# A change to a kernel

A Trainium2 kernel in Tile. Each change is traced through the code before it is run; then its result is given, and at the end why.

## The inputs

From the reference program:

~~~python
kernel_name = 'mk_gnn_preln_d1_gnn_r8_57709c'
_drawn_inputs = setup_inputs
def setup_inputs(seed: int=0):
    np.random.seed(seed)
    _w = jnp.asarray
    def _rec_inputs():
        import jax
        import jax.numpy as jnp
        _gk = jax.random.key(seed)
        x = -0.0003713 + 1 * jax.random.normal(jax.random.fold_in(_gk, 1), (12500, 128), jnp.float32)
        src = jax.random.randint(jax.random.fold_in(_gk, 2), (200000,), 0, 12500, jnp.int32)
        dst = jax.random.randint(jax.random.fold_in(_gk, 3), (200000,), 0, 12500, jnp.int32)
        _o = jnp.argsort(dst, stable=True)
        src = src[_o]
        dst = dst[_o]
        return (x, src, dst)
    x, src, dst = _rec_inputs()
    def _L0_gnn_setup():
        import jax, jax.numpy as jnp
        import numpy as np
        N, E, D, H = (12500, 75000, 128, 512)
        key = jax.random.key(seed)
        ks = jax.random.split(key, 9)
        s = 0.05
        return {'z': jax.random.normal(ks[0], (N, D), dtype=jnp.float32), 'edge_index': jax.random.randint(ks[1], (2, E), 0, N, dtype=jnp.int64), 'Wg': jax.random.normal(ks[2], (D, D), dtype=jnp.float32) * s, 'Ws': jax.random.normal(ks[3], (D, D), dtype=jnp.float32) * s, 'bg': jnp.zeros((D,), dtype=jnp.float32), 'W1': jax.random.normal(ks[4], (D, H), dtype=jnp.float32) * s, 'b1': jnp.zeros((H,), dtype=jnp.float32), 'W2': jax.random.normal(ks[5], (H, H), dtype=jnp.float32) * s, 'b2': jnp.zeros((H,), dtype=jnp.float32), 'W3': jax.random.normal(ks[6], (H, D), dtype=jnp.float32) * s, 'b3': jnp.zeros((D,), dtype=jnp.float32)}
    _L0_gnn_all = _L0_gnn_setup()
    _L0_gnn_in = {k: v for k, v in _L0_gnn_all.items() if k in ('Wg', 'Ws', 'bg', 'W1', 'b1', 'W2', 'b2', 'W3', 'b3')}
    del _L0_gnn_all
    return {'x': x, 'src': src, 'dst': dst, 'L0_gnn_Wg': _L0_gnn_in['Wg'], 'L0_gnn_Ws': _L0_gnn_in['Ws'], 'L0_gnn_bg': _L0_gnn_in['bg'], 'L0_gnn_W1': _L0_gnn_in['W1'], 'L0_gnn_b1': _L0_gnn_in['b1'], 'L0_gnn_W2': _L0_gnn_in['W2'], 'L0_gnn_b2': _L0_gnn_in['b2'], 'L0_gnn_W3': _L0_gnn_in['W3'], 'L0_gnn_b3': _L0_gnn_in['b3']}
def setup_inputs(seed=0):
    import zlib
    import numpy as np
    out = dict(_drawn_inputs(seed))
    spreads = {'L0_gnn_bg': (0.0, 0.1),
     'L0_gnn_b1': (0.0, 0.1),
     'L0_gnn_b2': (0.0, 0.1),
     'L0_gnn_b3': (0.0, 0.1)}
    factors = {}
    for name, (base, spread) in spreads.items():
        noise = np.random.default_rng([zlib.crc32(name.encode()), seed]).standard_normal(out[name].shape)
        drawn = base * np.exp(spread * noise) if base else spread * noise
        out[name] = jnp.asarray(drawn.astype(out[name].dtype))
    for name, factor in factors.items():
        out[name] = (out[name] * factor).astype(out[name].dtype)
    return out
~~~

## The kernel

This version passes the check below. Parts that the changes do not touch are left out, as marked.

~~~python
from contextlib import ExitStack
import concourse.bass as bass
import concourse.tile as tile
from concourse import mybir
from concourse._compat import with_exitstack
F32 = mybir.dt.float32
BF16 = mybir.dt.bfloat16
I32 = mybir.dt.int32
U8 = mybir.dt.uint8
AF = mybir.ActivationFunctionType
ALU = mybir.AluOpType
AX = mybir.AxisListType
PSUM = bass.MemoryType.PSUM
P = 128
EPS = 1e-5
CPR = 16
BLK = 512
PIECE = 10
GRP = 8
NRAW = 10
RAW0 = 256
STEP = 112
AHEAD = 26
LATE, SOON = 28, 14
LEAD = 24
QUICK = 1312
SPREAD = 8
BEHIND = 2
EVERY = 4
AT = 3
SHARES = 75, 90
FROM, ENDS = 30, (1480, 1540)
MARGIN = 28
SUMS_AT, BANK = 1 << 25, 2048
AHEAD_OF_USE = 2
EDGE_BANK = 7
TOGETHER = 4
LOADS = 16
TAB_AT = 17728
WINDOWS = ((0, 144), (1496, 88), (1536, 56), (1552, 40))
W_RAW = 160
W = 24
W_MAX = max(W_RAW, *(w for _, w in WINDOWS))
TILE_EVERY = 14
PAST = 255
MAY_BE_OFF = 240
SEEN = 656
TOLD = 14
EARLY, WINDOW_BUFS = 5, 6
NCOPY = 4
GPIECE = 16
GAHEAD = 3
def windowed(ctx, tc, x, src, dst, Wg, Ws, bg, W1, b1, W2, b2, W3, b3, out, flag):
    nc = tc.nc
    N, D = x.shape
    (E,) = src.shape
    H = W1.shape[1]
    HM = H // P
    NT = -(-N // P)
    NP = NT * P
    ROW = CPR * P
    NROW = -(-E // ROW)
    FULL = E // ROW
    REST = E - FULL * ROW
    NCH = -(-E // P)
    LAST = E - (NCH - 1) * P
    NCOL = NROW * CPR
# ... lines 68 to 71 left out
    def raw(c):
        return RAW0 <= c < RAW1 and (c - RAW0) % STEP < GRP
    def first(w, span=per):
        return (span - w) // 2
    def window(c):
        if raw(c):
            return per * (c - c % GRP) + first(W_RAW, per * GRP), W_RAW
        w = [w for c0, w in WINDOWS if c0 <= c][-1]
        return per * c + first(w), w
# ... lines 81 to 94 left out
    for c in slots:
        shares = [n / k * (c < end) for n, k, end in zip(SHARES, within, ENDS)]
        owed = [o + n for o, n in zip(owed, [*shares, 1 - sum(shares)])]
        kind = max(range(3), key=lambda k: owed[k])
# ... lines 99 to 101 left out
    apart = sum(lanes, [])
    blocks, n = [], 0
    for w in [BLK] * (N // BLK - 1) + [BLK // 2] + [P] * 2 + [P - 16]:
        blocks.append((n, w))
        n += w
    blocks.append((n, N - n))
    assert 0 < N - n <= P
    reach = [[] for _ in blocks]
    for c in range(NCH):
        lo, w = window(c)
        for b, (n, m) in enumerate(blocks):
            if lo < n + m and lo + w > n:
                reach[b].append(c)
    across = [[c for c in reach[b] if c in reach[b + 1]] for b in range(len(blocks) - 1)] + [[]]
    inside = [[c for c in cs if c not in across[b] and (b == 0 or c not in across[b - 1])] for b, cs in enumerate(reach)]
    assert all(sum(c in cs for cs in across + inside) == 1 for c in range(NCH))
    def edge_span(b):
        spans = [window(c) for c in across[b]]
        return min(lo for lo, _ in spans), max(lo + w for lo, w in spans)
    CYCLE = BLK // per
    evenly = [b for b in range(len(blocks) - 1) if (b + 1) * BLK == blocks[b + 1][0]]
    edge_from = min((c - CYCLE * b for b in evenly for c in across[b]), default=0)
    edge_long = max((c - CYCLE * b for b in evenly for c in across[b]), default=0) - edge_from + 1
    SPOTS = range(CPR, max(across[evenly[-1]]) // CPR * CPR + CPR)
    def origin(b, at_edge):
        if at_edge:
            return blocks[b + 1][0] - BLK // 2 if b in evenly else edge_span(b)[0]
        return blocks[b][0]
    for b, (n, m) in enumerate(blocks):
        for at_edge, cs in enumerate((inside[b], across[b])):
            for c in cs:
                if c in SPOTS and not raw(c):
                    assert at_edge == ((c - edge_from) % CYCLE < edge_long) and (not at_edge or b in evenly)
                    assert at_edge or n == b * BLK
    dram = ctx.enter_context(tc.tile_pool(name="dram", bufs=1, space=bass.MemoryType.DRAM))
    const = ctx.enter_context(tc.tile_pool(name="const", bufs=1))
    raws = ctx.enter_context(tc.tile_pool(name="raws", bufs=1))
    rows_in = ctx.enter_context(tc.tile_pool(name="rows_in", bufs=AHEAD))
    ps_c = ctx.enter_context(tc.tile_pool(name="ps_c", bufs=1, space=PSUM))
    ps_a = ctx.enter_context(tc.tile_pool(name="ps_a", bufs=2, space=PSUM))
    ps_m = ctx.enter_context(tc.tile_pool(name="ps_m", bufs=4, space=PSUM))
    ps_b = ctx.enter_context(tc.tile_pool(name="ps_b", bufs=1, space=PSUM))
    rsrc = const.tile([P, NRAW, GRP], I32, name="rsrc")
    rdst = const.tile([P, NRAW, GRP], I32, name="rdst")
# ... lines 146 to 149 left out
    setup = tc.tile_pool(name="setup", bufs=1)
    sp = setup.__enter__()
    jp = sp.tile([P, P], I32, name="jp")
    nc.gpsimd.iota(jp, pattern=[[1, P]], base=0, channel_multiplier=-1)
    lane_i = sp.tile([P, W_MAX], I32, name="lane_i")
    nc.gpsimd.iota(lane_i, pattern=[[1, W_MAX]], base=0, channel_multiplier=0)
    chunk_i = sp.tile([NROW, CPR], I32, name="chunk_i")
    nc.gpsimd.iota(chunk_i, pattern=[[1, CPR]], base=0, channel_multiplier=CPR)
    cycle_i = sp.tile([NROW, CPR], I32, name="cycle_i")
    nc.gpsimd.iota(cycle_i, pattern=[[1, CPR]], base=CYCLE - edge_from, channel_multiplier=CPR)
    raw_i = sp.tile([P, NRAW], I32, name="raw_i")
    nc.gpsimd.iota(raw_i, pattern=[[per * STEP, NRAW]], base=window(RAW0)[0], channel_multiplier=0)
    raw_rows = []
    for g in range(NRAW):
        t = raws.tile([P, GRP, D], F32, name=f"raw{g}")
# ... lines 165 to 170 left out
    ident = const.tile([P, P], F32, name="ident")
    nc.vector.tensor_scalar(ident, jp, 0.0, None, op0=ALU.is_equal)
    eps = const.tile([P, 1], F32, name="eps")
    nc.vector.memset(eps, EPS)
    shared = ps_c.tile([P, BLK], F32, name="shared")
# ... lines 176 to 178 left out
    nc.vector.tensor_copy(lane, lane_i)
    def flat(t):
        return t.rearrange("p a b -> p (a b)")
    htab = dram.tile([NP, D], F32, name="htab")
    bytes_at = dram.tile([ahead_of + NROW * ROW + past_end], U8, name="bytes_at")
    tab = const.tile([P, NP], F32, name="tab")
    scol = const.tile([P, NCOL], I32, name="scol")
    places = const.tile([NROW, CPR // EVERY, P], I32, name="places")
    dloc = const.tile([P, NCOL], F32, name="dloc")
    partner = const.tile([P, NROW, CPR // EVERY], F32, name="partner")
    OHS = 5
    oh_bufs = [const.tile([P, GRP, W], F32, name=f"oh{i}") for i in range(OHS)]
    near = const.tile([P, NRAW, GRP], F32, name="near")
    degs = const.tile([P, NT], F32, name="degs")
    found = const.tile([P, NT], F32, name="found")
    firsts = const.tile([NROW, CPR], F32, name="firsts")
    bases = const.tile([NROW, CPR], I32, name="bases")
    spots = const.tile([NROW, CPR], I32, name="spots")
    zeros = const.tile([P, P], BF16, name="zeros")
    nc.vector.memset(zeros, 0.0)
    begins = const.tile([1, NT], I32, name="begins")
    parity = const.tile([P, 2], F32, name="parity")
    for i in range(2):
        nc.vector.tensor_scalar(parity[:, i : i + 1], jp[:, :1], -1.0, float(i * P), op0=ALU.mult, op1=ALU.add)
    def spread(f, k):
        return f[:, :, None].to_broadcast([P, k, D])
    def centre(pool, xt, k, stats, bufs=2):
        nc.vector.tensor_reduce(stats[:, 0], xt, AX.X, ALU.add)
        nc.vector.scalar_tensor_tensor(xt, spread(stats[:, 0], k), -1.0 / D, xt, op0=ALU.mult, op1=ALU.add)
        sq = (pool.tile([P, PIECE, D], F32, name="sq") if bufs > 1 else pool.tile([P, GRP, W_RAW], F32, name="ohr", bufs=1)[:, :, :D])[:, :k]
        if bufs > 1:
            nc.scalar.activation(sq, xt, AF.Square)
        else:
            nc.vector.tensor_tensor(sq, xt, xt, op=ALU.mult)
        nc.vector.tensor_reduce(stats[:, 1], sq, AX.X, ALU.add)
    def factors(stats):
        nc.scalar.activation(stats[:, 1], stats[:, 1], AF.Sqrt, bias=eps, scale=1.0 / D)
        nc.vector.reciprocal(stats[:, 1], stats[:, 1])
    def scale(h, xt, k, stats):
        nc.vector.scalar_tensor_tensor(h, xt, 0.0, spread(stats[:, 1], k), op0=ALU.max, op1=ALU.mult)
    with tc.tile_pool(name="ln", bufs=2) as ln:
        def indices(name, a, pad, keep):
            r = sp.tile([NROW, ROW], I32, name="idx_raw")
# ... lines 222 to 233 left out
            else:
                r8 = sp.tile([NROW, ROW], U8, name="r8")
# ... lines 236 to 238 left out
                past = sp.tile([1, max(ahead_of, past_end)], U8, name="past")
# ... lines 240 to 242 left out
            rf = sp.tile([NROW, ROW], F32, name="idx_f")
            nc.vector.tensor_copy(rf, r)
            if name == "dst":
                by_chunk = rf.rearrange("r (q p) -> r q p", p=P)
                nc.vector.tensor_copy(firsts, by_chunk[:, :, 0])
                base = sp.tile([NROW, CPR], F32, name="base")
                nc.vector.tensor_tensor(base, firsts, lo, op=ALU.max)
                nc.vector.tensor_tensor(base, base, hi, op=ALU.min)
                nc.vector.tensor_copy(bases, base)
                in_bank = []
                for shift, span, add in (
                    (BLK, 2 * BLK, SUMS_AT + BANK), (BLK // 2, BLK, SUMS_AT + EDGE_BANK * BANK)
                ):
                    i = sp.tile([NROW, CPR], I32, name=f"in_bank{len(in_bank)}")
                    nc.vector.tensor_scalar(i, base, float(shift), None, op0=ALU.add)
                    nc.vector.tensor_scalar(i, i, span - 1, None, op0=ALU.bitwise_and)
                    f = sp.tile([NROW, CPR], F32, name=f"in_bank_f{len(in_bank)}")
# ... lines 260 to 263 left out
                at_edge = sp.tile([NROW, CPR], F32, name="at_edge")
# ... lines 265 to 268 left out
                nc.vector.tensor_tensor(
                    by_chunk, by_chunk, base[:, :, None].to_broadcast([NROW, CPR, P]), op=ALU.subtract
                )
            for q0 in range(0, CPR, 4):
                p = ps_m.tile([P, 4, P], F32, name="pm")
                for q in range(4):
                    nc.tensor.transpose(p[:, q, :NROW], rf[:, (q0 + q) * P : (q0 + q + 1) * P], ident[:NROW, :NROW])
                keep(q0, p[:, :, :NROW].rearrange("p q r -> p r q"))
            if name == "dst":
                firsts_of = sp.tile([NROW, CPR // EVERY, P], F32, name="firsts_of")
                nc.vector.memset(firsts_of[:, :, : P // 2], -1.0)
                nc.vector.tensor_copy(firsts_of[:, :, P // 2 :], by_chunk[:, AT::EVERY, : P // 2])
                p = ps_m.tile([P, 4, P], F32, name="pm")
                for q in range(CPR // EVERY):
                    nc.tensor.transpose(p[:, q, :NROW], firsts_of[:, q, :], ident[:NROW, :NROW])
                nc.vector.tensor_copy(partner, p[:, : CPR // EVERY, :NROW].rearrange("p q r -> p r q"))
        def by_row(t):
            return t.rearrange("p (r q) -> p r q", q=CPR)
        def keep_src(q0, p):
            nc.vector.tensor_copy(by_row(scol)[:, :, q0 : q0 + 4], p)
        def keep_dst(q0, p):
            nc.vector.tensor_copy(by_row(dloc)[:, :, q0 : q0 + 4], p)
        pieces = [(0, 4), (4, PIECE - 4)] + [(t, min(PIECE, NT - t)) for t in range(PIECE, NT, PIECE)]
        for i, (t0, k) in enumerate(pieces):
            xt = ln.tile([P, PIECE, D], F32, name="xt", bufs=3)
            whole = min(N - t0 * P, k * P) // P
            rest = min(N - t0 * P, k * P) - whole * P
            if rest:
                nc.vector.memset(xt[:, whole, :], 0.0)
            nc.sync.dma_start(xt[:, :whole, :], x[t0 * P : (t0 + whole) * P, :].rearrange("(t p) d -> p t d", p=P))
            if rest:
                nc.sync.dma_start(xt[:rest, whole, :], x[(t0 + whole) * P : N, :])
            if i == 1:
                indices("src", src, 0, keep_src)
            stats = ps_a.tile([P, BLK], F32, name="agg")[:, : 2 * k].rearrange("p (s t) -> p s t", s=2)
# ... lines 304 to 306 left out
            h = ln.tile([P, PIECE, D], F32, name="h", bufs=2)
            scale(h[:, :k], xt, k, stats)
            nc.sync.dma_start(htab[t0 * P : (t0 + k) * P, :].rearrange("(t p) d -> p t d", p=P), h[:, :k])
            for a in range(0, k, 4):
                n = min(4, k - a)
                p = ps_m.tile([P, 4, P], F32, name="pm")
                for t in range(n):
                    nc.tensor.transpose(p[:, t, :], h[:, a + t, :], ident)
                nc.scalar.copy(tab[:, (t0 + a) * P : (t0 + a + n) * P], p[:, :n, :].rearrange("p t n -> p (t n)"))
        number = sp.tile([NROW, CPR], F32, name="number")
        nc.vector.tensor_copy(number, chunk_i)
        lo, hi, more = (sp.tile([NROW, CPR], F32, name=n) for n in ("lo", "hi", "more"))
# ... lines 319 to 325 left out
        nc.vector.tensor_scalar(lo, lo, 0.0, None, op0=ALU.max)
        nc.vector.tensor_scalar(hi, hi, float(N - W), None, op0=ALU.min)
        indices("dst", dst, pad_dst, keep_dst)
        steps = dloc[:, RAW0:RAW1].rearrange("p (u k) -> p u k", k=STEP)
        nc.vector.tensor_copy(near, steps[:, :, :GRP])
        nc.vector.tensor_tensor(
            steps[:, :, :GRP], rdst, raw_i[:, :, None].to_broadcast([P, NRAW, GRP]), op=ALU.subtract
        )
    setup.__exit__(None, None, None)
    wg = const.tile([P, D], F32, name="wg")
    nc.scalar.dma_start(wg, Wg)
    ws = const.tile([P, D], F32, name="ws")
    nc.scalar.dma_start(ws, Ws)
    w1 = const.tile([P, H], F32, name="w1")
    nc.scalar.dma_start(w1, W1)
    w2 = const.tile([P, HM, H], F32, name="w2")
    nc.scalar.dma_start(w2, W2.rearrange("(k p) f -> p k f", p=P))
    w3 = const.tile([P, HM, D], F32, name="w3")
    nc.scalar.dma_start(w3, W3.rearrange("(k p) f -> p k f", p=P))
    bgc = const.tile([P, 1], F32, name="bgc")
    nc.scalar.dma_start(bgc, bg.rearrange("(p o) -> p o", o=1))
    b1c = const.tile([P, HM], F32, name="b1c")
    b2c = const.tile([P, HM], F32, name="b2c")
    for m in range(HM):
        nc.scalar.dma_start(b1c[:, m : m + 1], b1[m * P : (m + 1) * P].rearrange("(p o) -> p o", o=1))
        nc.scalar.dma_start(b2c[:, m : m + 1], b2[m * P : (m + 1) * P].rearrange("(p o) -> p o", o=1))
    b3c = const.tile([P, 1], F32, name="b3c")
    nc.scalar.dma_start(b3c, b3.rearrange("(p o) -> p o", o=1))
    first_only = const.tile([P, 2], F32, name="first_only")
    nc.vector.memset(first_only[:, :1], -1.0)
    nc.vector.memset(first_only[:, 1:], 0.0)
    both_first = const.tile([P, 2], F32, name="both_first")
    nc.vector.memset(both_first[:, :1], 1.0)
    nc.vector.memset(both_first[:, 1:], 0.0)
    ident_ones = const.tile([P, 1], F32, name="ident_ones")
    nc.vector.memset(ident_ones, 1.0)
    ed = ctx.enter_context(tc.tile_pool(name="ed", bufs=3))
    ml = ctx.enter_context(tc.tile_pool(name="ml", bufs=2))
    rows_t, ohs, acc = {}, {}, {}
    class pe:
        def matmul(*a, **k):
            tc.keep_in_program_order(nc.tensor.matmul(*a, **k))
        def transpose(*a, **k):
            tc.keep_in_program_order(nc.tensor.transpose(*a, **k))
    def sp_dma(*a):
        tc.keep_in_program_order(nc.sync.dma_start(*a))
    def gather(c):
        r = rows_in.tile([P, D], F32, name="rows")
        nc.gpsimd.indirect_dma_start(
            out=r, out_offset=None, in_=htab,
            in_offset=bass.IndirectOffsetOnAxis(ap=scol[:, c : c + 1], axis=0),
        )
        rows_t[c] = r
    def offsets(lane, c, p0):
        r, q = divmod(c, CPR)
        kind = (mybir.EngineType.Activation, mybir.EngineType.DVE)[lane]
        loads, vs = nc.values_load_multi_w_load_instructions(
            places[r : r + 1, q // EVERY, p0 : p0 + LOADS], engines=[kind], min_val=TAB_AT,
            max_val=TAB_AT + (N - 1) * 4,
            skip_runtime_bounds_check_because="src holds rows of x, as the indirect DMAs take it to",
        )
        for ld in loads:
            if lane and last:
                tc.add_manual_dep(
# ... lines 390 to 396 left out
    def two(lane, c, p0):
        by_pair = columns[c].rearrange("p (t i) -> p i t", t=2)
        at_v = dict(offsets(lane, c, p0))
        for p in range(p0, p0 + LOADS, 2):
            a, b = (tab[:, bass.ds((at_v[q] - TAB_AT) // 4, 1)] for q in (p, p + 1))
            yield p, by_pair[:, p // 2], a, b
    def column_copies():
        for c in lanes[0]:
            columns[c] = ed.tile([P, P], F32, name="cols1", bufs=4)
            for p0 in range(0, P, LOADS):
                for p, to, a, b in two(0, c, p0):
                    act.activation(to, both_first, AF.Identity, bias=b, scale=a)
                    if (p + 2) % TOGETHER == 0:
                        yield
    def column_pairs():
        for c in lanes[1]:
            columns[c] = ed.tile([P, P], F32, name="cols2", bufs=6)
            for p0 in range(0, P, LOADS):
                for p, to, a, b in two(1, c, p0):
                    last[:] = [tc.keep_in_program_order(nc.vector.scalar_tensor_tensor(
                        to, first_only, a, b.to_broadcast([P, 2]), op0=ALU.mult, op1=ALU.subtract
                    ))]
                yield
    def turn(c):
        pt, both = ps_m.tile([P, 4, P], F32, name="pm"), columns.pop(c)
        pe.transpose(pt[:, 0, :], both, ident)
        r = ed.tile([P, D], F32, name="turned", bufs=6)
        act.activation(r, pt[:, 0, :], AF.Copy, scale=-1.0 if c in lanes[0] else 1.0)
        rows_t[c] = r
    class act:
        def activation(*a, **k):
            tc.keep_in_program_order(nc.scalar.activation(*a, **k))
        def copy(*a):
            tc.keep_in_program_order(nc.scalar.copy(*a))
    def raw_stats(i):
        return stats_raw[:, :, i * GRP : (i + 1) * GRP]
    def raw_scaled(i):
        h = raw_rows[i]
        scale(h, h, GRP, raw_stats(i))
        for j in range(GRP):
            rows_t[RAW0 + i * STEP + j] = h[:, j]
    nearby, newest = {}, []
    def onehot(g):
        k = min(GRP, NCH - g * GRP)
        is_raw = raw(g * GRP)
        w = W_RAW if is_raw else W
        oh = ed.tile([P, GRP, W_RAW], F32, name="ohr", bufs=1) if is_raw else oh_bufs[g % OHS]
        newest[:] = [nc.vector.tensor_tensor(
            oh[:, :k, :w], lane[:, None, :w].to_broadcast([P, k, w]),
            dloc[:, g * GRP : g * GRP + k][:, :, None].to_broadcast([P, k, w]), op=ALU.is_equal,
        )]
        for c in range(g * GRP, g * GRP + k):
            if c in lanes[0] or c in lanes[1]:
                r, q = divmod(c, CPR)
                nc.vector.scalar_tensor_tensor(
                    oh[:, c % GRP, :W], lane[:, :W], partner[:, r, q // EVERY : q // EVERY + 1], oh[:, c % GRP, :W],
# ... lines 453 to 455 left out
    def told_begins():
        less = flat(ed.tile([P, GRP, W_RAW], F32, name="ohr", bufs=1)).bitcast(U8)
        less = less[:NROW, : NT * CPR].rearrange("r (t q) -> r t q", q=CPR)
        nc.vector.scalar_tensor_tensor(
            less, firsts[:, None, :].to_broadcast([NROW, NT, CPR]), 1.0 / P,
            lane[:NROW, :NT, None].to_broadcast([NROW, NT, CPR]), op0=ALU.mult, op1=ALU.is_lt,
        )
        many = degs[:NROW, :]
        nc.vector.tensor_reduce(many, less, AX.X, ALU.add)
        p = flat(ps_m.tile([P, 4, P], F32, name="pm"))
        pe.matmul(p[:1, :NT], ident_ones[:NROW], many, start=True, stop=True)
        nc.vector.tensor_scalar(begins, p[:1, :NT], float(P), float(ahead_of - P - MAY_BE_OFF), op0=ALU.mult, op1=ALU.add)
    told = {}
    def seen(t):
# ... lines 470 to 478 left out
        w = ed.tile([P, SEEN], U8, name="nearby", bufs=WINDOW_BUFS)
        at_v = bytes_at[bass.ds(told.pop(t), (P - 1) * each + SEEN)]
        sp_dma(w, bass.AP(tensor=at_v.tensor, offset=at_v.offset, ap=[[each, P], [1, SEEN]]))
        nearby[t] = w
    def tallied(t):
# ... lines 484 to 487 left out
        if newest:
            tc.add_manual_dep(
# ... lines 490 to 496 left out
    def checked():
# ... lines 498 to 501 left out
        ext = const.tile([P, 2, k], F32, name="ext")
        nc.vector.memset(ext, 0.0)
        for i, (part, w) in enumerate(parts):
# ... lines 505 to 510 left out
        worst = const.tile([P, 2], F32, name="worst")
# ... lines 512 to 514 left out
    def outside(worst):
        k = N - (NT - 1) * P
        nc.vector.tensor_reduce(worst[:, 1:], found[:, : NT - 1], AX.X, ALU.add)
        nc.vector.tensor_tensor(worst[:k, 1:], worst[:k, 1:], found[:k, NT - 1 :], op=ALU.add)
        p = flat(ps_m.tile([P, 4, P], F32, name="pm"))
        pe.matmul(p[:1, :2], ident_ones, worst, start=True, stop=True)
        missed = const.tile([1, 1], F32, name="missed")
        nc.vector.tensor_scalar(missed, p[:1, 1:2], float(E), None, op0=ALU.not_equal)
        nc.vector.tensor_tensor(flag, p[:1, :1], missed, op=ALU.max)
    rds = {}
    def count(b):
        n, m = blocks[b]
        t0, t1 = n // P, -(-(n + m) // P)
        dg = flat(ps_m.tile([P, 4, P], F32, name="pm"))
        for t in range(t0, t1):
            pe.transpose(dg[:, (t - t0) * P : (t - t0 + 1) * P], degs[:, t : t + 1].to_broadcast([P, P]), ident)
        rd = ml.tile([P, BLK], F32, name="rd", bufs=2)
        act.copy(rd[:, :m], dg[:, n - t0 * P : n - t0 * P + m])
        rds[b] = rd
    edge = {}
    places_of = {}
    def fetch(c):
        r, q = divmod(c, CPR)
        k = next((i for i in range(q, CPR) if raw(r * CPR + i) or r * CPR + i == NCH), CPR)
        least, most = (SUMS_AT, SUMS_AT + 8 * BANK - 4) if c in SPOTS else (0, N - W)
        loads, vs = nc.values_load_multi_w_load_instructions(
            (spots if c in SPOTS else bases)[r : r + 1, q:k], engines=[mybir.EngineType.PE], min_val=least, max_val=most,
            skip_runtime_bounds_check_because="brought between its ends on VectorE",
        )
        for ld in loads:
            tc.keep_in_program_order(ld)
        places_of.update(enumerate(vs, c))
    def fetch_ahead(c):
        for d in range(1, AHEAD_OF_USE + 1):
            if c + d < NCH and not raw(c + d) and c + d not in places_of:
                fetch(c + d)
                return
    def place(c, b, at_edge, a0, a1):
        o = origin(b, at_edge)
        lo, w = window(c)
        if raw(c):
            return slice(max(lo, a0) - o, min(lo + w, a1) - o), slice(max(lo, a0) - lo, min(lo + w, a1) - lo)
        if c not in places_of:
            fetch(c)
        most = min(lo + w, a1) - W
        least = min(max(lo, a0), most)
        at_v = places_of.pop(c)
        if c in SPOTS:
            first_at = SUMS_AT + BANK * (EDGE_BANK if at_edge else 2 - b % 2)
            at_v = at_v.with_bounds(
                min_val=first_at + 4 * (least - o), max_val=first_at + 4 * (most - o), guaranteed_mod_val=0, out_of_modulus=4
            )
            return bass.ds((at_v - first_at) // 4, W), slice(0, W)
        return bass.ds(at_v.with_bounds(min_val=least, max_val=most) - o, W), slice(0, W)
    def cleared(pool, name, w, at=0):
        t = pool.tile([P, BLK], F32, name=name)
        pe.matmul(
            t[:, at : at + w], zeros, zeros[:, :1].to_broadcast([P, w]), start=True, stop=False, skip_group_check=True
        )
        return t
    def add(c):
        rows, oh = rows_t.pop(c), ohs[c // GRP][:, c % GRP]
        b = min(b for b, cs in enumerate(reach) if c in cs)
        n, m = blocks[b]
        if c in across[b]:
            e0, e1 = edge_span(b)
            if c == across[b][0]:
                edge[b] = cleared(ps_b, "edge", e1 - e0, e0 - origin(b, True))
            to, of = place(c, b, True, e0, e1)
            pe.matmul(
                edge[b][:, to], rows, oh[:, of], start=False, stop=(c == across[b][-1]), skip_group_check=True
            )
            if c == across[b][-1]:
                sums = ed.tile([P, 288], F32, name="sums", bufs=4)
                e = e0 - origin(b, True)
                act.copy(sums[:, : e1 - e0], edge.pop(b)[:, e : e + e1 - e0])
                edges[b] = sums
            return
        if b not in acc:
            acc[b] = cleared(ps_a, "agg", m)
        to, of = place(c, b, False, n, n + m)
        pe.matmul(
            acc[b][:, to], rows, oh[:, of], start=False, stop=(c == inside[b][-1]), skip_group_check=True
        )
    edges = {}
    def merged(b, mT):
        n, m = blocks[b]
        rd = rds.pop(b)
        parts = []
        if inside[b]:
            spans = [window(c) for c in inside[b]]
            parts.append((max(min(lo for lo, _ in spans), n), min(max(lo + w for lo, w in spans), n + m), acc[b], n))
        for e in (b - 1, b):
            if e >= 0 and across[e]:
                e0, e1 = edge_span(e)
                parts.append((max(e0, n), min(e1, n + m), edges[e], e0))
        cuts = sorted({a for a0, a1, _, _ in parts for a in (a0, a1)})
        for a0, a1 in zip(cuts, cuts[1:]):
# ... lines 613 to 618 left out
            nc.vector.tensor_tensor(out, s, rd[:, a0 - n : a1 - n], op=ALU.mult)
    xss, stores = {}, []
    def own_part(b):
        n0, n = blocks[b]
        whole = n // P
        if n == BLK:
            xb = ml.tile([P, BLK // P, D], F32, name="xb")
        else:
            xb = ml.tile([P, -(-n // P), D], F32, name=f"xs{b}", bufs=1)
        if whole:
            sp_dma(xb[:, :whole, :], x[n0 : n0 + whole * P, :].rearrange("(t p) d -> p t d", p=P))
        if n > whole * P:
            sp_dma(xb[: n - whole * P, whole, :], x[n0 + whole * P : n0 + n, :])
        xss[b] = xb
    mTs, h0s, h1s, h2s, h3s = {}, {}, {}, {}, {}
    def costs(b):
        n = blocks[b][1]
        return n, 4 * (n / 2400 + 0.003), 0.5 + n / 1200 + (BEHIND if at < lanes[0][-1] else 0)
    def wide(b):
        return (P, 2) if blocks[b][1] <= P else (BLK, 1)
    def mean(b):
        n, mm, hop = costs(b)
        yield 0, 0
        size, bufs = wide(b)
        mTs[b] = ml.tile([P, size], F32, name=f"mT_{size}", bufs=bufs)
        merged(b, mTs[b])
    def part0(b):
        n, mm, hop = costs(b)
        n0 = blocks[b][0]
        yield mm, 0
        p0 = flat(ps_m.tile([P, 4, P], F32, name="pm"))
        pe.matmul(p0[:, :n], ws, tab[:, n0 : n0 + n], start=True, stop=False)
        yield mm, n / 90
        pe.matmul(p0[:, :n], wg, mTs.pop(b)[:, :n], start=False, stop=True)
        size, bufs = wide(b)
        h0s[b] = ml.tile([P, size], F32, name=f"h0_{size}", bufs=bufs)
        act.activation(h0s[b][:, :n], p0[:, :n], AF.Relu, bias=bgc)
    def part1(b, spread):
        n, mm, hop = costs(b)
        size, bufs = wide(b)
        h0, h1s[b] = h0s.pop(b), ml.tile([P, HM, size], F32, name=f"h1_{size}", bufs=bufs)
        for m in range(HM):
            if spread and m > 1:
                yield 0, 0
            yield mm, hop if m == 0 else 0
            p1 = flat(ps_m.tile([P, 4, P], F32, name="pm"))
            pe.matmul(p1[:, :n], w1[:, m * P : (m + 1) * P], h0[:, :n], start=True, stop=True)
            act.activation(h1s[b][:, m, :n], p1[:, :n], AF.Tanh, bias=b1c[:, m : m + 1])
    def part2(b):
        n, mm, hop = costs(b)
        size, bufs = wide(b)
        if n == BLK:
            own_part(b)
        h1, h2s[b] = h1s.pop(b), ml.tile([P, HM, size], F32, name=f"h2_{size}", bufs=bufs)
        for m in range(HM):
            p2 = flat(ps_m.tile([P, 4, P], F32, name="pm"))
            for kk in range(HM):
                yield mm, hop if m == 0 and kk == HM - 1 else 0
                pe.matmul(
                    p2[:, :n], w2[:, kk, m * P : (m + 1) * P], h1[:, kk, :n], start=(kk == 0), stop=(kk == HM - 1)
                )
            act.activation(h2s[b][:, m, :n], p2[:, :n], AF.Tanh, bias=b2c[:, m : m + 1])
    def part3(b):
        n, mm, hop = costs(b)
        h2 = h2s.pop(b)
        p3 = flat(ps_m.tile([P, 4, P], F32, name="pm"))
        for kk in range(HM):
            yield mm, hop if kk == HM - 1 else 0
            pe.matmul(p3[:, :n], w3[:, kk, :], h2[:, kk, :n], start=(kk == 0), stop=(kk == HM - 1))
        size, bufs = wide(b)
        h3s[b] = ml.tile([P, size], F32, name=f"h3_{size}", bufs=bufs)
        act.activation(h3s[b][:, :n], p3[:, :n], AF.Identity, bias=b3c)
    def part4(b):
        n0, (n, mm, hop) = blocks[b][0], costs(b)
        k, whole = -(-n // P), n // P
        rest = n - whole * P
        xb, h3 = xss.pop(b), h3s.pop(b)
        yield k * 0.25, hop
        po = ps_m.tile([P, BLK // P, P], F32, name="pm")
        for t in range(k):
            r = min(P, n - t * P)
            pe.matmul(po[:r, t, :], h3[:, t * P : t * P + r], ident, start=True, stop=True, skip_group_check=True)
        o = ml.tile([P, BLK // P, D], F32, name="o")
        if whole:
            nc.vector.tensor_tensor(o[:, :whole], po[:, :whole], xb[:, :whole], op=ALU.add)
            stores.append((at, out[n0 : n0 + whole * P, :].rearrange("(t p) d -> p t d", p=P), o[:, :whole, :]))
        if rest:
            nc.vector.tensor_tensor(o[:rest, whole], po[:rest, whole], xb[:rest, whole], op=ALU.add)
            stores.append((at, out[n0 + whole * P : n0 + n, :], o[:rest, whole, :]))
    def one_by_one(*parts):
        for part in parts:
            yield from part()
    def layers(b, prev, older):
        part = lambda f, *a: lambda: f(*a)
        of = lambda block, *parts: [] if block is None else [part(f, block) for f in parts]
        if reach[b][-1] + LEAD < QUICK:
            return one_by_one(
                part(mean, b), *of(older, part3), part(part0, b), *of(prev, part2), *of(older, part4),
                part(part1, b, True),
            )
        return one_by_one(
            *of(older, part3), *of(prev, part2), *of(older, part4), *of(prev, part3, part4),
            part(mean, b), part(part0, b), part(part1, b, False), *of(b, part2, part3, part4),
        )
    order = [c for c in range(NCH) if not raw(c) and c not in apart]
    def load_times(lane):
        use = [sum(o < c for o in order) for c in lanes[lane]]
        if not use:
            return
        step = (use[-1] - use[0]) // max(1, len(use) - 1)
        use = [max(FROM - 46 + MARGIN, use[0] - step), *use]
        some = LOADS if lane else TOGETHER
        for i in range(len(lanes[lane])):
            for k in range(P // some):
                yield max(FROM - 30, use[i] + (use[i + 1] - use[i]) * k * some // P - (MARGIN + GRP if lane else MARGIN))
    loading = [
        (loads, list(load_times(i))) for i, loads in enumerate((column_copies(), column_pairs()))
# ... lines 736 to 740 left out
    def store(upto):
        while stores and stores[0][0] <= upto:
            sp_dma(*stores.pop(0)[1:])
    def soonest():
        two = work[: 2 if len(work) > 1 and work[1][3] < work[0][3] and work[0][4] else 1]
        return min(two, key=lambda w: max(w[2], now), default=None)
    def go_on(w):
        nonlocal now
        if w:
            now = max(now, w[2]) + w[1]
            w[1:4] = *next(w[0], (None, 0)), w[3] + 1
            w[2] += now
            if w[1] is None:
                work.remove(w)
# ... lines 755 to 760 left out
    for c in range(NCH):
        g = c // GRP
        at = c
        store(c - (SOON if c >= QUICK else LATE))
        if c % GRP == 0 and g + 2 < ngrp:
            onehot(g + 2)
# ... lines 767 to 774 left out
        if c % (GRP // 2) == 0 and g + 2 < ngrp:
            copies, times = loading[1]
            while times and times[0] <= behind:
                times.pop(0)
                next(copies, 0)
        while c % GRP == GRP // 2 and counted < len(blocks) and reach[counted][-1] // GRP <= g + (c >= QUICK):
            count(counted)
            counted += 1
# ... lines 783 to 785 left out
        if not raw(c) and c not in apart:
            behind += 1
            copies, times = loading[0]
            while times and times[0] <= behind:
                times.pop(0)
                next(copies, 0)
            while turns and turns[0][0] <= behind:
                turn(turns.pop(0)[1])
        if c >= QUICK:
            there = 7.5 + 1.251 * (NRAW * GRP + order.index(c)) if c not in apart else 0
            if c == QUICK:
                now = there - SPREAD
# ... lines 798 to 800 left out
        add(c)
        lead = LEAD if c < QUICK else 2
        if done < len(blocks) and (c - lead if across[done] else c) >= reach[done][-1]:
            quick = reach[done][-1] + LEAD >= QUICK
            prev, older = (i if i >= 0 and reach[i][-1] + LEAD < QUICK else None for i in (done - 1, done - 2))
            older = None if quick and prev is None else older
            work.append([layers(done, prev, older), 0, 0, 0, quick and blocks[done][1] <= P])
            done += 1
        if c % TILE_EVERY == 1 and c // TILE_EVERY < NT:
# ... lines 810 to 814 left out
        if c < QUICK:
            if c % 2 == 0:
                go_on(work[0] if work else None)
                fetch_ahead(c)
        if c == QUICK:
            for b, (_, n) in enumerate(blocks):
                if n < BLK:
                    own_part(b)
    while soonest():
        go_on(soonest())
        store(NCH)
def general(ctx, tc, x, src, dst, Wg, Ws, bg, W1, b1, W2, b2, W3, b3, out):
    nc = tc.nc
    N, D = x.shape
    (E,) = src.shape
    H = W1.shape[1]
    HM = H // P
    assert D == P and H % P == 0
    NT = -(-N // P)
    NP = NT * P
    TAIL = N - (NT - 1) * P
    NR = NP + P
    ROW = CPR * P
    NROW = -(-E // ROW)
    FULL = E // ROW
    REST = E - FULL * ROW
    NGROUP = -(-E // (NCOPY * P))
    assert NROW <= P and NT <= P and TAIL < P and REST
    dram = ctx.enter_context(tc.tile_pool(name="g_dram", bufs=1, space=bass.MemoryType.DRAM))
    const = ctx.enter_context(tc.tile_pool(name="g_const", bufs=1))
    keep = ctx.enter_context(tc.tile_pool(name="g_keep", bufs=1))
    htab = dram.tile([NP, D], F32, name="htab")
    agg = [dram.tile([NR, D], F32, name=f"agg{j}") for j in range(NCOPY)]
    jp = const.tile([P, P], I32, name="jp")
    nc.gpsimd.iota(jp, pattern=[[1, P]], base=0, channel_multiplier=-1)
    ident = const.tile([P, P], F32, name="ident")
    nc.vector.tensor_scalar(ident, jp, 0.0, None, op0=ALU.is_equal)
    before = const.tile([P, P], F32, name="before")
    nc.vector.tensor_scalar(before, jp, 0.0, None, op0=ALU.is_lt)
    lane_i = const.tile([P, P], I32, name="lane_i")
    nc.gpsimd.iota(lane_i, pattern=[[1, P]], base=0, channel_multiplier=0)
    lane = const.tile([P, P], BF16, name="lane")
    nc.vector.tensor_copy(lane, lane_i)
    spare_i = const.tile([P, 1], I32, name="spare_i")
    nc.gpsimd.iota(spare_i, pattern=[[1, 1]], base=NP, channel_multiplier=1)
    spare = const.tile([P, 1], F32, name="spare")
    nc.vector.tensor_copy(spare, spare_i)
    eps = const.tile([P, 1], F32, name="eps")
# ... lines 863 to 865 left out
    for i, (t0, nt) in enumerate(pieces):
        xt = keep.tile([P, nt, D], F32, name=f"x{i}")
# ... lines 868 to 875 left out
    cols_pool = tc.tile_pool(name="g_cols", bufs=1)
    cols = cols_pool.__enter__()
    setup = tc.tile_pool(name="g_setup", bufs=1)
    sp = setup.__enter__()
    raw = {}
    for name, a, pad in (("src", src, 0), ("dst", dst, N)):
        r = sp.tile([NROW, ROW], I32, name=f"{name}_raw")
# ... lines 883 to 889 left out
    wg = const.tile([P, D], F32, name="wg")
    nc.scalar.dma_start(wg, Wg)
    ws = const.tile([P, D], F32, name="ws")
    nc.scalar.dma_start(ws, Ws)
    w1 = const.tile([P, H], F32, name="w1")
    nc.scalar.dma_start(w1, W1)
    w2 = const.tile([P, HM, H], F32, name="w2")
    nc.scalar.dma_start(w2, W2.rearrange("(k p) f -> p k f", p=P))
    w3 = const.tile([P, HM, D], F32, name="w3")
    nc.scalar.dma_start(w3, W3.rearrange("(k p) f -> p k f", p=P))
    bgc = const.tile([P, 1], F32, name="bgc")
    nc.scalar.dma_start(bgc, bg.rearrange("(p o) -> p o", o=1))
    b1c = const.tile([P, HM], F32, name="b1c")
    b2c = const.tile([P, HM], F32, name="b2c")
# ... lines 904 to 906 left out
    b3r = const.tile([P, D], F32, name="b3r")
    nc.scalar.dma_start(b3r, bass.AP(tensor=b3.tensor, offset=b3.offset, ap=[[0, P], [1, D]]))
    ZC = NR * D // P // 9
    zero = sp.tile([P, ZC], F32, name="zero")
    nc.gpsimd.memset(zero, 0.0)
    for j in range(NCOPY):
        flat = agg[j].rearrange("(p r) d -> p (r d)", p=P)
# ... lines 914 to 916 left out
    NCOL = NROW * CPR
    dcol = cols.tile([P, NROW, CPR], F32, name="dcol")
    scol = cols.tile([P, NROW, CPR], I32, name="scol")
    ps_tr = tc.tile_pool(name="g_ps_tr", bufs=2, space=PSUM)
    pst = ps_tr.__enter__()
    for name, col in (("src", scol), ("dst", dcol)):
        rf = sp.tile([NROW, ROW], F32, name=f"{name}_f", tag="rf")
        nc.vector.tensor_copy(rf, raw[name])
        for q0 in range(0, CPR, 4):
            p = pst.tile([P, 4, P], F32, name="tr")
# ... lines 927 to 931 left out
    to_spare = cols.tile([P, NCOL], F32, name="to_spare")
    nc.vector.tensor_scalar(to_spare, dcol, -1.0, spare, op0=ALU.mult, op1=ALU.add)
    dint = sp.tile([P, NCOL], I32, name="dint")
    nc.vector.tensor_copy(dint, dcol)
    part = sp.tile([P, NCOL], I32, name="part")
    nc.vector.tensor_scalar(part, dint, P - 1, None, op0=ALU.bitwise_and)
    dlow = cols.tile([P, NCOL], BF16, name="dlow")
    nc.vector.tensor_copy(dlow, part)
    part2 = sp.tile([P, NCOL], I32, name="part2", tag="part")
    nc.vector.tensor_scalar(part2, dint, 7, None, op0=ALU.logical_shift_right)
    dhigh = cols.tile([P, NCOL], BF16, name="dhigh")
    nc.vector.tensor_copy(dhigh, part2)
    hT = []
    with tc.tile_pool(name="g_ln", bufs=2) as ln:
        for i, (t0, nt) in enumerate(pieces):
            st = ln.tile([P, GPIECE, 6], F32, name="st")
            mv = ln.tile([P, GPIECE, 2], F32, name="mv")
# ... lines 949 to 951 left out
            rstd = ln.tile([P, GPIECE], F32, name="rstd")
            shift = ln.tile([P, GPIECE], F32, name="shift")
# ... lines 954 to 958 left out
            h = ln.tile([P, GPIECE, D], F32, name="h")
# ... lines 960 to 964 left out
            ht = keep.tile([P, nt * P], F32, name=f"hT{i}")
            for a in range(0, nt, 4):
                k = min(4, nt - a)
                p = pst.tile([P, 4, P], F32, name="tr")
# ... lines 969 to 977 left out
    rdeg = keep.tile([P, NT], F32, name="rdeg")
    G = NCOPY
    with (
        tc.tile_pool(name="g_ed", bufs=2) as ed,
        tc.tile_pool(name="g_ed_in", bufs=GAHEAD + 1) as ed_in,
        tc.tile_pool(name="g_ps_b", bufs=2, space=PSUM) as ps_b,
        tc.tile_pool(name="g_ps_s", bufs=2, space=PSUM) as ps_s,
        tc.tile_pool(name="g_ps_d", bufs=1, space=PSUM) as ps_d,
    ):
        deg = ps_d.tile([P, NT], F32, name="deg")
        def gather(g):
            rows = ed_in.tile([P, G, D], F32, name="rows")
            for j in range(G):
                c = g * G + j
                nc.gpsimd.indirect_dma_start(
                    out=rows[:, j, :], out_offset=None, in_=htab,
                    in_offset=bass.IndirectOffsetOnAxis(ap=scol[:, c : c + 1], axis=0),
                )
            return rows
        def add(g, rows):
            cs = slice(g * G, (g + 1) * G)
            across = ps_b.tile([P, G, P], F32, name="across")
# ... lines 1000 to 1002 left out
            same = ed.tile([P, G, P], F32, name="same")
# ... lines 1004 to 1006 left out
            dup = ed.tile([P, G, P], F32, name="dup")
            nc.vector.tensor_tensor(dup, same, before[:, None, :].to_broadcast([P, G, P]), op=ALU.mult)
            cnt = ed.tile([P, G], F32, name="cnt")
            nc.vector.tensor_reduce(cnt, dup, AX.X, ALU.add)
            off = ed.tile([P, G], F32, name="off")
            nc.vector.scalar_tensor_tensor(off, cnt, 0.0, to_spare[:, cs], op0=ALU.is_gt, op1=ALU.mult)
            idx = ed.tile([P, G], I32, name="idx", bufs=4)
            nc.vector.tensor_tensor(idx, off, dcol[:, cs], op=ALU.add)
            sums = ps_s.tile([P, G, D], F32, name="sums")
            for j in range(G):
                nc.tensor.matmul(sums[:, j, :], same[:, j, :], rows[:, j, :], start=True, stop=True)
            sums_sb = ed.tile([P, G, D], F32, name="sums_sb", bufs=4)
# ... lines 1019 to 1024 left out
            low = ed.tile([P, G, P], BF16, name="low")
# ... lines 1026 to 1029 left out
            high = ed.tile([P, G, NT], BF16, name="high")
# ... lines 1031 to 1047 left out
    with (
        tc.tile_pool(name="g_ml_in", bufs=3) as ml_in,
        tc.tile_pool(name="g_ml", bufs=2) as ml,
        tc.tile_pool(name="g_ps_t", bufs=2, space=PSUM) as ps_t,
        tc.tile_pool(name="g_ps_m", bufs=4, space=PSUM) as ps_m,
        tc.tile_pool(name="g_ps_o", bufs=2, space=PSUM) as ps_o,
    ):
        for t0 in range(0, NT, 4):
# ... lines 1056 to 1058 left out
            parts = ml_in.tile([P, NCOPY, 4, D], F32, name="parts")
# ... lines 1060 to 1064 left out
            mean = ml.tile([P, 4, D], F32, name="mean")
            nc.vector.tensor_tensor(mean[:, :k], parts[:, 0, :k], parts[:, 1, :k], op=ALU.add)
            other = ml.tile([P, 4, D], F32, name="other")
# ... lines 1068 to 1072 left out
            pt = ps_t.tile([P, 4, P], F32, name="pt")
            for t in range(k):
                nc.tensor.transpose(pt[:, t, :], mean[:, t, :], ident)
            mT = ml.tile([P, 4 * P], F32, name="mT")
            nc.vector.tensor_copy(mT[:, :n], pt[:, :k, :].rearrange("p t n -> p (t n)"))
            p0 = ps_m.tile([P, 4 * P], F32, name="pm")
            nc.tensor.matmul(p0[:, :n], ws, hT[i][:, a * P : a * P + n], start=True, stop=False)
            nc.tensor.matmul(p0[:, :n], wg, mT[:, :n], start=False, stop=True)
            h0 = ml.tile([P, 4 * P], F32, name="h0")
            nc.scalar.activation(h0[:, :n], p0[:, :n], AF.Relu, bias=bgc)
            h1 = ml.tile([P, HM, 4 * P], F32, name="h1")
            for m in range(HM):
                p1 = ps_m.tile([P, 4 * P], F32, name="pm")
                nc.tensor.matmul(p1[:, :n], w1[:, m * P : (m + 1) * P], h0[:, :n], start=True, stop=True)
                nc.scalar.activation(h1[:, m, :n], p1[:, :n], AF.Tanh, bias=b1c[:, m : m + 1])
            h2 = ml.tile([P, HM, 4 * P], F32, name="h2")
            for m in range(HM):
                p2 = ps_m.tile([P, 4 * P], F32, name="pm")
# ... lines 1091 to 1096 left out
            po = ps_o.tile([P, 4, D], F32, name="po")
# ... lines 1098 to 1103 left out
            o = ml.tile([P, 4, D], F32, name="o")
# ... lines 1105 to 1112 left out
def gnn_kernel(ctx: ExitStack, tc: tile.TileContext, *args):
    nc = tc.nc
    keep = ctx.enter_context(tc.tile_pool(name="flags", bufs=1))
    flag = keep.tile([1, 1], I32, name="flag")
    with ExitStack() as inner:
        windowed(inner, tc, *args, flag)
    outside = nc.values_load(flag, min_val=0, max_val=P)
    with tc.If(outside > 0):
        with ExitStack() as inner:
            general(inner, tc, *args)
_INS = [
# ... lines 1124 to 1126 left out
_OUTS = [((12500, 128), "float32")]
def kernel(**inputs):
# ... lines 1129 to 1135 left out
    for name in _INS:
        a = _np.ascontiguousarray(inputs[name])
        arrays[f"in_{name}_dram"] = a
        args.append(nc.dram_tensor(f"in_{name}_dram", a.shape, _mybir.dt.from_np(a.dtype), kind="ExternalInput").ap())
    for i, (shape, dtype) in enumerate(_OUTS):
        dt = _mybir.dt.from_np(_np.dtype(dtype))
        args.append(nc.dram_tensor(f"out_{i}_dram", shape, dt, kind="ExternalOutput").ap())
# ... lines 1143 to 1148 left out
~~~

## The check

Each version is built for the chip and then run in the instruction-level simulator with its race detector on. The run must end, and the outputs must be finite and agree with the reference within bounds. A version can fail by a data race, a semaphore race, a deadlock, NaN or inf, wrong values, a read of memory that it has not written, or a refusal by the build. The simulator fills memory that was never written with NaN and refuses most reads of bytes that still belong to an earlier tile. Tile gives a tile its slot at its first write; tiles of one tag take their slots in the order in which the code first writes them, while other ready work may be reordered; a deadlock over slots is found when the kernel is built.

## Change 1, to the kernel above

~~~diff
--- before.py
+++ after.py
@@ -28,7 +28,7 @@
 BEHIND = 2
 EVERY = 4
 AT = 3
-SHARES = 75, 90
+SHARES = 74, 90
 FROM, ENDS = 30, (1480, 1540)
 MARGIN = 28
 SUMS_AT, BANK = 1 << 25, 2048
@@ -349,8 +349,8 @@
     for m in range(HM):
         nc.scalar.dma_start(b1c[:, m : m + 1], b1[m * P : (m + 1) * P].rearrange("(p o) -> p o", o=1))
         nc.scalar.dma_start(b2c[:, m : m + 1], b2[m * P : (m + 1) * P].rearrange("(p o) -> p o", o=1))
-    b3c = const.tile([P, 1], F32, name="b3c")
-    nc.scalar.dma_start(b3c, b3.rearrange("(p o) -> p o", o=1))
+    b3r = const.tile([P, D], F32, name="b3r")
+    nc.scalar.dma_start(b3r, bass.AP(tensor=b3.tensor, offset=b3.offset, ap=[[0, P], [1, D]]))
     first_only = const.tile([P, 2], F32, name="first_only")
     nc.vector.memset(first_only[:, :1], -1.0)
     nc.vector.memset(first_only[:, 1:], 0.0)
@@ -630,7 +630,7 @@
         if n > whole * P:
             sp_dma(xb[: n - whole * P, whole, :], x[n0 + whole * P : n0 + n, :])
         xss[b] = xb
-    mTs, h0s, h1s, h2s, h3s = {}, {}, {}, {}, {}
+    mTs, h0s, h1s, h2s = {}, {}, {}, {}
     def costs(b):
         n = blocks[b][1]
         return n, 4 * (n / 2400 + 0.003), 0.5 + n / 1200 + (BEHIND if at < lanes[0][-1] else 0)
@@ -679,25 +679,27 @@
                 )
             act.activation(h2s[b][:, m, :n], p2[:, :n], AF.Tanh, bias=b2c[:, m : m + 1])
     def part3(b):
-        n, mm, hop = costs(b)
-        h2 = h2s.pop(b)
-        p3 = flat(ps_m.tile([P, 4, P], F32, name="pm"))
-        for kk in range(HM):
-            yield mm, hop if kk == HM - 1 else 0
-            pe.matmul(p3[:, :n], w3[:, kk, :], h2[:, kk, :n], start=(kk == 0), stop=(kk == HM - 1))
-        size, bufs = wide(b)
-        h3s[b] = ml.tile([P, size], F32, name=f"h3_{size}", bufs=bufs)
-        act.activation(h3s[b][:, :n], p3[:, :n], AF.Identity, bias=b3c)
+        xb, (k, rest) = xss[b], divmod(blocks[b][1], P)
+        yield 0, 0
+        if k:
+            nc.vector.tensor_tensor(xb[:, :k], xb[:, :k], b3r[:, None, :].to_broadcast([P, k, D]), op=ALU.add)
+        if rest:
+            nc.vector.tensor_tensor(xb[:rest, k], xb[:rest, k], b3r[:rest], op=ALU.add)
     def part4(b):
         n0, (n, mm, hop) = blocks[b][0], costs(b)
         k, whole = -(-n // P), n // P
         rest = n - whole * P
-        xb, h3 = xss.pop(b), h3s.pop(b)
-        yield k * 0.25, hop
-        po = ps_m.tile([P, BLK // P, P], F32, name="pm")
-        for t in range(k):
-            r = min(P, n - t * P)
-            pe.matmul(po[:r, t, :], h3[:, t * P : t * P + r], ident, start=True, stop=True, skip_group_check=True)
+        xb, h2 = xss.pop(b), h2s.pop(b)
+        for kk in range(HM):
+            yield k * 0.3, hop if kk == HM - 1 else 0
+            if kk == 0:
+                po = ps_m.tile([P, BLK // P, P], F32, name="pm")
+            for t in range(k):
+                r = min(P, n - t * P)
+                pe.matmul(
+                    po[:r, t, :], h2[:, kk, t * P : t * P + r], w3[:, kk, :],
+                    start=(kk == 0 and t == 0), stop=(kk == HM - 1), skip_group_check=True,
+                )
         o = ml.tile([P, BLK // P, D], F32, name="o")
         if whole:
             nc.vector.tensor_tensor(o[:, :whole], po[:, :whole], xb[:, :whole], op=ALU.add)
@@ -713,11 +715,10 @@
         of = lambda block, *parts: [] if block is None else [part(f, block) for f in parts]
         if reach[b][-1] + LEAD < QUICK:
             return one_by_one(
-                part(mean, b), *of(older, part3), part(part0, b), *of(prev, part2), *of(older, part4),
-                part(part1, b, True),
+                part(mean, b), *of(older, part3, part4), part(part0, b), *of(prev, part2), part(part1, b, True),
             )
         return one_by_one(
-            *of(older, part3), *of(prev, part2), *of(older, part4), *of(prev, part3, part4),
+            *of(older, part3, part4), *of(prev, part2, part3, part4),
             part(mean, b), part(part0, b), part(part1, b, False), *of(b, part2, part3, part4),
         )
     order = [c for c in range(NCH) if not raw(c) and c not in apart]
~~~

### Trace

1. The hunks, in order.
- `SHARES` 75 to 74: lane 0's share of the chunks; it touches `lanes`, `order`, `load_times`.
- `b3c` [128,1] becomes `b3r` [128,128] fp32 in `const`, loaded with `ap=[[0, P], [1, D]]`.
- `h3s` is dropped, with tags `h3_512` (1 buf) and `h3_128` (2 bufs).
- `part3` now adds `b3r` into `xss[b]` in place on VectorE, with one yield in place of four.
- `part4` accumulates `h2 @ w3` into `po` (tag `pm`, one bank) over kk and t, `start` only at kk = 0, t = 0.
- `layers` runs `part3, part4` of `older` together, before `part0(b)`.

2. Shapes. N // 512 = 24, so there are 23 blocks of 512 (up to 11776), then 256, 128, 128, 112 (up to 12400), then 100. NCH = 1563. H = 512, HM = 4. SBUF gains 512 B per partition for `b3r` and loses 2048 + 2×512 B, so the total shrinks.

3. The `b3r` load. The repeat is on the DRAM source and each destination element is named once. The Trainium skill, page "DMA: Bandwidth & Descriptors", allows a source to repeat. The DMA is traced in the weight section, before any `part3` reads it. `b3c` had one reader, the activation that is removed.

4. The value. The old path formed p3[f, node] = Σ w3[k, f]·h2[k, node], added b3[f] and transposed through `ident`. The new matmul has lhsT `h2[:, kk, t*P : t*P + r]` ([128, r]) and rhs `w3[:, kk, :]` ([128, 128]), which gives out[node, f] of shape [r, 128], matching `po[:r, t, :]`. Both operands are fp32 in SBUF. In `xb[p, t, f]` the feature lies on the free axis, and `b3r[p, f] = b3[f]`, so `o = po + xb` equals x + b3 + h2·W3.

5. Do four groups in one bank survive a single `start`? `po` is 4×128×4 = 2048 B, one bank. The Trainium skill, page "PSUM — Partial Sum Buffer", says the first flagged matmul clears the written-bits of the whole bank on the quadrants it writes, and an unflagged matmul overwrites where the bit is clear. It names this idiom for disjoint columns.
- Block of 512: (0,0) has r = 128 and clears all four quadrants. (0,1), (0,2), (0,3) write columns 128 to 511 with clear bits and overwrite. Trips kk = 1, 2, 3 add. The last is (3,3).
- Block of 256: k = 2, both r = 128, same pattern.
- Blocks of 112 and 100: k = 1, a plain group. ⌈112/32⌉ = ⌈100/32⌉ = 4 quadrants.
No block has a narrow t = 0 followed by a wider t. The page's warning, a second flagged matmul in the bank while a group is open, would here need another tile in that bank, since `po` itself has only one flagged matmul. A `pm` tile fills its bank and holds it until `o` has read it.

6. Order inside the group. Every matmul goes through `pe.matmul`, which calls `tc.keep_in_program_order`, and that page states that matmuls start and complete in program order. So (0,0) clears before (0,1) writes. `stop=True` falls on each t at kk = 3, each in its own columns, and `skip_group_check=True` is passed on all of them.

7. Reads of `po` and `xb`. `po[:, :whole]` covers t < whole with r = 128, all written. `po[:rest, whole]` covers exactly the r rows written. In `part3`, `divmod(112, 128)` = (0, 112) touches `xb[:112, 0]`, which `own_part` loaded by `xb[: n - whole * P, whole, :]`. For 256 it is (2, 0), and `xs23` has two tiles. Both SBUF inputs start at partition 0.

8. Does `xss[b]` exist when `part3(b)` starts, now that it reads it before its first yield? For 512 blocks `part2` calls `own_part(b)`, and `part2(b)` is traced in the work item before the one holding `part3(b)`, or earlier in the same item. Short blocks are loaded at c == 1312. Block 23 starts at node 11776, chunk about 11776/8 = 1472, well after. Block b ends near chunk 64(b+1), so b = 19 gives about 1290 + 24 ≥ 1312 and is the first quick block, unless lines left out shift it by one. It runs `part3, part4` for 17, then `part2, part3, part4` for 18, then its own. Each block gets `part3` once, so the bias is added once. `soonest` interleaves two items only when `work[0][4]` holds, which means blocks of at most 128 with `prev` and `older` both None.

9. Slots in SBUF. Tag `h2_512` has one buf. In item b the order is `part4(b-2)` (last reader of h2 of b−2), then `part2(b-1)` (first write of the next). The reader is traced first, on TensorE, and the ScalarE write comes later in program order. Tag `xb` has 2 bufs: `part4(b-2)` reads its `xb` before `own_part(b-1)` allocates. Tag `o` has 2 bufs: the store of o(b−2) is traced 28 chunks later (14 in quick mode), and the final loop calls `store(NCH)` after each step. In item 19, three `part4` calls follow: 17, 18, 19. The old order had the same three, with 17's later than now. The move lengthens the gap between the first and the third. The pacing lines 798 to 800 are left out.

10. Slots of `pm` (4 bufs). `po` now stays open over three further yields, as `p3` did in the old `part3`. Between yields, `turn` and `count` take `pm` tiles whose only reader, an ScalarE copy, is traced at once. So at most one long-lived tile per running item is open, two under interleaving, which leaves two free slots. Two interleaved short blocks hold 2 of `h2_128`'s 2 bufs, each released in its own `part4`. The release of `po` needs the VectorE add, whose inputs are `po` and `xb`. The in-place add on `xb` waits on the loads of `xb` and `b3r`, traced before it. No cycle appears.

11. Removed waits. The h3 activation and the `ident` matmuls go, with their dependencies. Tile derives the new ones from the accesses: load, then add, then `o` read on `xb`; TensorE writes, then VectorE read on `po`.

12. Pace. Yields per ordinary item: old 1 + 4 + 2 + 16 + 1 + 6 = 30; new 1 + 1 + 4 + 2 + 16 + 6 = 30. With one `go_on` per two chunks and 64 chunks per block, the items keep up as before, so `agg` (2 bufs) is released on the same timing.

13. `SHARES`. One chunk fewer goes to lane 0, and it falls to another kind. `load_times`, `turn` and `onehot` derive from `lanes` by membership. Lines 81 to 94 and 99 to 101, which build `slots` and `lanes`, are left out. The printed lines hold no count fixed at 75.

14. Weighing. No printed line leads to a fault. The riskiest new access is the unflagged first write `po[:r, t, :]` for t ≥ 1, closed by `start=(kk == 0 and t == 0)` at full width together with `keep_in_program_order`. The remaining risks are a slot cycle from the shifted lane schedule and a check on the groups, neither shown by the printed code. The version is expected to pass.

Verdict before the run: it passes the check (chance of passing: 82 in 100).

### Result

The version passed the check.

## Why change 1 passed

A near version read memory that it had not written, or went out of bounds:

~~~text
RuntimeError: Attempt to read data for sbuf tensor xs26_60409 (id: 1788) accessed memory that's potentially conflicting with
  - h_671 (line 307, id: 76)
~~~

From that version to this one:

~~~diff
--- before.py
+++ after.py
@@ -680,7 +680,10 @@
             act.activation(h2s[b][:, m, :n], p2[:, :n], AF.Tanh, bias=b2c[:, m : m + 1])
     def part3(b):
-        xb, k = xss[b], -(-blocks[b][1] // P)
+        xb, (k, rest) = xss[b], divmod(blocks[b][1], P)
         yield 0, 0
-        nc.vector.tensor_tensor(xb[:, :k], xb[:, :k], b3r[:, None, :].to_broadcast([P, k, D]), op=ALU.add)
+        if k:
+            nc.vector.tensor_tensor(xb[:, :k], xb[:, :k], b3r[:, None, :].to_broadcast([P, k, D]), op=ALU.add)
+        if rest:
+            nc.vector.tensor_tensor(xb[:rest, k], xb[:rest, k], b3r[:rest], op=ALU.add)
     def part4(b):
         n0, (n, mm, hop) = blocks[b][0], costs(b)
~~~

The place most open to a break is the new in-place add in `part3`, because it reads `xb` tiles that `own_part` fills only in part. The block list ends 256, 128, 128, 112, 100, so block 26 has 112 nodes. Its tile `xs26` is [128, 1, 128], and the load `xb[: n - whole * P, whole, :]` writes partitions 0 to 111 only. The passing line takes `divmod(blocks[b][1], P)` = (0, 112) and adds on `xb[:rest, k]`, exactly the loaded partitions.

The near version rounded up with `-(-blocks[b][1] // P)` = 1 and read `xb[:, :k]` on all 128 partitions. The message names `xs26_60409` against `h_671`: likely partitions 112 to 127, which still held bytes of the earlier tile `h`. The rule comes from that message, for a VectorE add like this one: every byte read must first be written under the tile's own name. Block 27, with 100 nodes, has the same shape of read; no run shows it. The add into `o` already used `xb[:rest, whole]`.

The second risk, up to four column groups in one bank, is closed by `start=(kk == 0 and t == 0)`, the disjoint-column idiom that the Trainium skill's page "PSUM — Partial Sum Buffer" gives. The chip was not run.

The trace in hindsight. Step 7 decided it: it ran `divmod(112, 128)` = (0, 112) against the load in `own_part`, the very read that the near version broke. Steps 5 and 6 closed the shared bank. 

Step 13 rested on the left-out lines that build `slots` and `lanes`. Step 8 estimated block 19 as the first quick block, and step 9 leaned on that estimate and on left-out pacing lines. Step 6 took the acceptance of the groups on `skip_group_check=True` alone. The pass settles both doubts of step 14 for this version: no slot cycle arose from the shifted lanes, and the groups were accepted.

To carry over. When a change adds a read, an in-place add included, on a tile whose last block is loaded on fewer than 128 partitions, compare the partition range of the new read with that of the load for each short block; a count rounded up to whole tiles reads partitions that the load never wrote.
